# A change to a kernel

A Trainium2 kernel in raw Bass. Each change is traced through the code before it is run; then its result is given, and at the end why.

## The inputs

From the reference program:

~~~python
kernel_name = 'mk_lm_tower_d2_tok_ids256_r4_e459e1'
~~~

The reference program's inputs, by name, type and shape:

~~~text
x: int32 [8, 1024]
L0_tok_emb_table: float32 [256, 64]
L0_tok_W1: float32 [64, 128]
L0_tok_b1: float32 [64]
L0_tok_W2: float32 [64, 64]
L0_tok_b2: float32 [64]
L0_tok_gamma: float32 [64]
L0_tok_beta: float32 [64]
L0_attn_wq: float32 [512, 65]
L0_attn_wv: float32 [512, 65]
L0_attn_wk: float32 [8, 64]
L0_attn_fanout_w: float32 [64, 65]
L0_attn_a2a: int32 [255]
L0_ffn_W_gat: float32 [64, 16]
L0_ffn_att_src: float32 [4, 4]
L0_ffn_att_dst: float32 [4, 4]
L0_ffn_b_gat: float32 [16]
L0_ffn_ln_gamma: float32 [16]
L0_ffn_ln_beta: float32 [16]
L0_ffn_W1: float32 [4, 64, 128]
L0_ffn_b1: float32 [4, 128]
L0_ffn_W2: float32 [4, 128, 64]
L0_ffn_b2: float32 [4, 64]
L0_ffn_edge_index: int32 [2, 262144]
L1_attn_Wq: float32 [64, 64]
L1_attn_Wk: float32 [64, 64]
L1_attn_Wv: float32 [64, 64]
L1_ffn_router_w: float32 [8, 64]
L1_ffn_w1: float32 [8, 64, 64]
L1_ffn_b1: float32 [8, 64]
L1_ffn_w2: float32 [8, 64, 64]
L1_ffn_b2: float32 [8, 64]
~~~

## The kernel

This version passes the check below. Parts that the changes do not touch are left out, as marked.

~~~python
import concourse.bass as bass
from concourse import mybir
from concourse.alu_op_type import AluOpType as ALU
from contextlib import ExitStack
F32 = mybir.dt.float32
BF16 = mybir.dt.bfloat16
I32 = mybir.dt.int32
U8 = mybir.dt.uint8
F16 = mybir.dt.float16
ACT = mybir.ActivationFunctionType
AX = mybir.AxisListType
P = 128
BATCH, SEQ, D = 8, 1024, 64
NODES = BATCH * SEQ
TILES = NODES // P
EDGES = 262144
COLS = EDGES // P
KEY_BASE = 0x30000000
GH, GE = 4, 4
GF = GH * GE
# ... lines 21 to 25 left out
class Stage(ExitStack):
# ... lines 27 to 32 left out
    def sb(self, name, shape, dt=F32):
        return self.enter_context(self.nc.sbuf_tensor(self.tag + name, shape, dt))
    def ps(self, name, shape, dt=F32):
        return self.enter_context(self.nc.psum_tensor(self.tag + name, shape, dt))
    def sem(self, name):
        s = self.enter_context(self.nc.semaphore(self.tag + name))
        self.used.append(s)
        return s
# ... lines 41 to 45 left out
        def _(sp):
            for s in c.used:
                sp.sem_clear(s)
            c.used.clear()
class Done:
    def __init__(self, sem, base=0):
        self.sem, self.base, self.n = sem, base, 0
    def add(self, instruction, by=1):
        instruction.then_inc(self.sem, by)
        self.n += by
        return self.base + self.n
    def wait(self, engine):
        engine.wait_ge(self.sem, self.base + self.n)
# ... lines 59 to 76 left out
        def _(dve):
            dve.wait_ge(const_step, 2)
            nc.vector.tensor_copy(c.ident_b[:, :], c.ident[:, :])
            nc.vector.tensor_copy(c.upper_b[:, :], c.upper[:, :])
            nc.vector.tensor_copy(c.iota_b[:, :], c.iota_i[:, :])
            nc.vector.tensor_copy(c.part_f[:, :], c.part_i[:, :])
VOCAB, HEADS0, KEYS = 256, 8, 255
EPS = 1e-5
def load_all(engine, pairs, sem):
    for tile, array in pairs:
        engine.dma_start(tile, array).then_inc(sem, 16)
def on_every_partition(array, n):
    return array.rearrange("(o n) -> o n", o=1).to_broadcast([P, n])
class Norm:
# ... lines 91 to 95 left out
        self.inv = ctx.sb(name + "_inv", [P, T])
        self.var_ready = ctx.sem(name + "_var_ready")
        self.std_ready = ctx.sem(name + "_std_ready")
    def wide(self, stat):
        return stat[:, :].unsqueeze(2).to_broadcast([P, self.T, self.n])
    def centre(self, dve, done, x, centred, square, between=lambda: None):
# ... lines 102 to 126 left out
def token_tables(nc, c, w, tab_h, tab_x, tab_xt):
    with Stage(nc, c) as ctx:
        sb = ctx.sb
        sem = ctx.sem
# ... lines 131 to 133 left out
        centred, square = sb("centred", [P, 2, D]), sb("square", [P, 2, D])
        hid_ps = ctx.ps("hid_ps", [D, VOCAB])
        out_ps = ctx.ps("out_ps", [P, 2, D])
        xt_ps = ctx.ps("xt_ps", [D, VOCAB])
        loaded, hid_done, act_done, out_done, x_done, xt_done, step = map(
            sem, ("loaded", "hid_done", "act_done", "out_done", "x_done", "xt_done", "step"))
# ... lines 140 to 142 left out
            def _(sp):
                load_all(sp, [(emb_t[:, :], w["emb_t"]), (w1_t[:, :], w["tok_w1_t"]), (b1[:, :], w["tok_b1"]),
                              (w2_t[:, :], w["tok_w2_t"]), (gamma[:, :], on_every_partition(w["tok_gamma"], D)),
                              (beta[:, :], on_every_partition(w["tok_beta"], D))], loaded)
# ... lines 147 to 159 left out
            def _(act):
                act.wait_ge(loaded, 16 * 6)
                act.wait_ge(hid_done, 1)
                nc.scalar.activation(hid[0:D, :], hid_ps[:, :], ACT.Relu, bias=b1[:, 0:1]).then_inc(act_done, 1)
                n1.root(act)
                n2.root(act)
# ... lines 166 to 185 left out
class WordTiles:
    HALF, BLOCKS, PAIRS = 64, VOCAB // 64, HEADS0 // 2
# ... lines 188 to 190 left out
        sb = s.sb
# ... lines 192 to 202 left out
    def sum_gaps(self, pe, first, last):
        nc, HALF = self.nc, self.HALF
# ... lines 205 to 214 left out
        pair, block = row // 4, row % 4
# ... lines 216 to 227 left out
def word_projections(nc, c, w, tab_xt, t):
    HALF, BLOCKS, PAIRS = t.HALF, t.BLOCKS, t.PAIRS
    with Stage(nc, c) as ctx:
        sb, ps, sem = ctx.sb, ctx.ps, ctx.sem
# ... lines 232 to 236 left out
        loaded, consts, picked, q_done, q_read, k_done, v_done, v_read, keys_ready, step = map(
            sem, ("loaded", "consts", "picked", "q_done", "q_read", "k_done", "v_done", "v_read", "keys_ready", "step"))
        with nc.Block() as block:
            @block.sync
            def _(sp):
                load_all(sp, [(wq_t[:, :, :, :], w["wq_t"].rearrange("i (a h o) -> i a h o", a=PAIRS, h=2)),
                              (wv_t[:, :, :, :], w["wv_t"].rearrange("i (a h o) -> i a h o", a=PAIRS, h=2)),
                              (wk[:, :], w["wk_pairs"]), (t.fan_t[:, :], w["fan_t"]),
                              (t.fan_b[:, :], w["fan_t"][D:D + 1, :].to_broadcast([P, D]))], loaded)
            @block.gpsimd
            def _(pool):
                nc.gpsimd.memset(t.pick[:, :], 0.0)
                nc.gpsimd.iota(block_word_i[:, :], [[HALF, BLOCKS]], base=0, channel_multiplier=1).then_inc(consts, 1)
# ... lines 250 to 301 left out
            def _(act):
                act.wait_ge(keys_ready, 1)
                nc.scalar.mul(t.negkey[:, :], key[:, :, :].rearrange("p a u -> p (a u)"), -1.0)
def word_values(nc, c, w, tab_h, tab_x, t, words, chosen, chosen_table, plain_table, bounds):
    HALF, BLOCKS, PAIRS = t.HALF, t.BLOCKS, t.PAIRS
    with Stage(nc, c) as ctx:
        sb, ps, sem = ctx.sb, ctx.ps, ctx.sem
# ... lines 309 to 311 left out
        inv = sb("inv", [P, 2, HEADS0, BATCH])
# ... lines 313 to 319 left out
        cleared, e_ready, counted, weighed_ready, den_done, num_done, num_read, gate_in, gate_out, turn_in, turned, turn_out, step = map(
            sem, ("cleared", "e_ready", "counted", "weighed_ready", "den_done", "num_done", "num_read", "gate_in", "gate_out", "turn_in",
                  "turned", "turn_out", "step"))
        with nc.Block() as block:
            @block.gpsimd
            def _(pool):
                for h in range(2):
                    nc.gpsimd.memset(e[(1 - h) * HALF:(2 - h) * HALF, h], 0.0).then_inc(cleared, 1)
                bounds.gather(pool)
            @block.sync
            def _(sp):
                bounds.shift(sp)
            @block.scalar
            def _(act):
                for h in range(2):
                    r = slice(h * HALF, (h + 1) * HALF)
                    nc.scalar.activation(e[r, h].rearrange("p b a v -> p (b a) v"), t.dist[r, :, :], ACT.Exp).then_inc(e_ready, 1)
                act.wait_ge(gate_in, 1)
                nc.scalar.activation(gate[:, :, :, :], total[:, :, :, :], ACT.Exp, scale=-1.702).then_inc(gate_out, 1)
# ... lines 339 to 430 left out
KINDS_HI = 2 + 2 * BATCH
SPLITS, GROUPS, SLOTS = 3, 3, 6
CODE_BITS = 12
CODE_MID = 1472.0
GC = 16
COL_GROUPS = COLS // GC
NAME_UNITS = 2
def name_edges(nc, c, w, codes, lo_row, hi_row, wt):
    NH = NODES // P
    KEYS_A = 255
    with Stage(nc, c) as ctx:
        sb = ctx.sb
        table = sb("table", [P, NH], F16)
# ... lines 444 to 455 left out
        chosen = turns.sb("chosen", [P, SEQ // P])
        turn_ps = [turns.ps(f"turn_ps{j}", [P, COLS // 2], BF16) for j in range(4)]
        tok_ps, chosen_ps = turns.ps("tok_ps", [P, NH]), turns.ps("chosen_ps", [P, SEQ // P])
        loaded, src_in, made, step, codes_ready, tok_ready, names_ready, turned, turned_sb, tok_turned, counted, sent = (
            ctx.sem(s) for s in ("loaded", "src_in", "made", "step", "codes_ready", "tok_ready", "names_ready", "turned", "turned_sb",
                                 "tok_turned", "counted", "sent"))
        with turns, nc.Block() as block:
            @block.gpsimd
            def _(pool):
                nc.gpsimd.iota(place_i[:, :], [[1, SEQ]], base=0, channel_multiplier=0)
                nc.gpsimd.memset(named_i[:, :], -1).then_inc(made, 1)
# ... lines 467 to 495 left out
            def _(act):
                for n, tile in enumerate((lo_t, hi_t)):
                    for j in range(2):
                        act.wait_ge(turned, 2 * n + j + 1)
                        nc.scalar.copy(tile[:, j * COLS // 2:(j + 1) * COLS // 2], turn_ps[2 * n + j][:, :]).then_inc(turned_sb, 1)
# ... lines 501 to 548 left out
        hot = sb("hot", [P, 2, GC * P], F16)
        kept = sb("kept", [P, 2, GC * P // 2], F16)
        lo_in, hi_in = [ctx.sem(f"lo_in{j}") for j in range(4)], [ctx.sem(f"hi_in{j}") for j in range(4)]
        hot_ready, picked, kept_ready, told, read = (
            ctx.sem(s) for s in ("hot_ready", "picked", "kept_ready", "told", "read"))
# ... lines 554 to 617 left out
            def _(act):
                for band in range(COL_GROUPS // BAND):
                    wt.make_gaps(act, band * BAND * NAME_UNITS, (band + 1) * BAND * NAME_UNITS)
                    act.wait_ge(told, (band + 1) * BAND)
                    nc.scalar.copy(codes[:, band * BAND * GC:(band + 1) * BAND * GC],
                                   code_ps[band % 2][:, :, :, :].rearrange("p g s j -> p (g s j)")).then_inc(read, 1)
def sort_edges(nc, c, edge_index, codes, sorted_keys, wt):
# ... lines 625 to 627 left out
    with Stage(nc, c) as ctx:
        sb = ctx.sb
        dst, kind = sb("dst", [P, COLS], I32), sb("kind", [P, COLS], I32)
# ... lines 631 to 640 left out
        loaded, step, flipped, turned, evacuated, crossed = (
            ctx.sem(s) for s in ("loaded", "step", "flipped", "turned", "evacuated", "crossed"))
        with nc.Block() as block:
            @block.sync
            def _(sp):
                sp.dma_start(dst[:, :], edge_index[1].rearrange("(p c) -> p c", p=P)).then_inc(loaded, 16)
# ... lines 647 to 754 left out
BLOCKS = COLS // BLOCK
class Bounds:
    def __init__(self, nc, s, sorted_dst, start_i, end_i, empty):
        sb = s.sb
# ... lines 759 to 761 left out
        self.total, self.after, self.found = sb("total", [P, 1]), sb("after", [P, TILES]), sb("found", [P, TILES])
# ... lines 763 to 773 left out
    def bound_step(self, dve, n):
        v, got, half = self.nc.vector, self.got, slice(0, TILES // 2)
# ... lines 776 to 782 left out
        elif n in (2, 3):
            half = slice((n - 2) * TILES // 2, (n - 1) * TILES // 2)
            dve.wait_ge(self.counted, n - 1)
            v.tensor_reduce(self.count[:, half], got[:, half], AX.X, ALU.add).then_inc(self.counted, 1)
# ... lines 787 to 793 left out
        elif n == 8:
            dve.wait_ge(self.next_in, 16)
            dve.wait_ge(self.ended, 2)
            v.tensor_tensor(self.empty[:, :], self.after[:, :], self.start[:, :], ALU.is_equal).then_inc(self.ended, 1)
# ... lines 798 to 805 left out
def find_segments(nc, c, sorted_keys, bounds, start_rows, x_rows, not_first, minus_low, has_none):
    with Stage(nc, c) as ctx:
        sb = ctx.sb
# ... lines 809 to 815 left out
        earlier, change = sb("earlier", [P, 2, BLOCKS]), sb("change", [P, 2, BLOCKS], BF16)
# ... lines 817 to 822 left out
        names, filled, step, dst_ready, part_ready, shifted, kept, below_ready, matched = (
            ctx.sem(s) for s in ("names", "filled", "step", "dst_ready", "part_ready", "shifted", "kept", "below_ready", "matched"))
        with nc.Block() as block:
            @block.gpsimd
            def _(pool):
                nc.gpsimd.iota(node_i[:, :, :], [[1, TILES], [TILES, P]], base=0, channel_multiplier=0)
                nc.gpsimd.iota(mine_i[:, :], [[1, TILES]], base=0, channel_multiplier=TILES).then_inc(names, 1)
                nc.gpsimd.memset(zero_fill[:, :], 0.0).then_inc(filled, 1)
            @block.sync
            def _(sp):
# ... lines 833 to 842 left out
                for q in range(4):
                    sp.dma_start(x_rows[D:P].rearrange("d t n -> d (t n)")[:, q * COLS:(q + 1) * COLS], zero_fill[0:D, :]).then_inc(filled, 16)
                sp.wait_ge(filled, 1 + 16 * (GH + 4))
                sp.wait_ge(kept, 16)
            @block.tensor
            def _(pe):
                pe.wait_ge(below_ready, 1)
                for t in range(TILES):
                    for k in range(2):
                        nc.tensor.matmul(lead_ps[t // 16][:, t % 16], below[:, t], change[:, k], start=(k == 0), stop=(k == 1))
                    last = nc.tensor.matmul(which_ps[:, t:t + 1], below[:, t], ones_b[:, :], start=True, stop=True)
                last.then_inc(matched, 1)
                nc.tensor.matmul(total_ps[:, :], c.ones[:, :], valid[:, :], start=True, stop=True).then_inc(matched, 1)
# ... lines 856 to 908 left out
def load_words(nc, c, w, words, chosen):
    with Stage(nc, c) as ctx:
        sb = ctx.sb
# ... lines 912 to 917 left out
        loaded, made, named_loaded, names_ready, counted, step = (
            ctx.sem(n) for n in ("loaded", "made", "named_loaded", "names_ready", "counted", "step"))
        with nc.Block() as block:
            @block.gpsimd
            def _(pool):
                nc.gpsimd.iota(place_i[:, :], [[1, SEQ]], base=0, channel_multiplier=0)
                nc.gpsimd.memset(named_i[:, :], -1).then_inc(made, 1)
            @block.sync
            def _(sp):
                sp.dma_start(words_i[:, :], on_every_partition(w["tokens"], NODES)).then_inc(loaded, 16)
                sp.wait_ge(made, 1)
                with nc.allow_non_contiguous_dma(reason="255 words"):
                    sp.dma_start(named_i[:, 0:1], w["a2a"][0:P].rearrange("(p o) -> p o", o=1)).then_inc(named_loaded, 16)
                    sp.dma_start(named_i[0:KEYS - P, 1:2], w["a2a"][P:KEYS].rearrange("(p o) -> p o", o=1)).then_inc(named_loaded, 16)
            @block.vector
            def _(dve):
                done = Done(step)
# ... lines 935 to 939 left out
                for j in range(2):
                    last = nc.vector.tensor_scalar(names[:, j], place[:, :], named[:, j:j + 1], None, ALU.is_equal)
                last.then_inc(names_ready, 1)
                dve.wait_ge(counted, 1)
                nc.vector.tensor_copy(chosen[:, :].rearrange("p (a n) -> p a n", a=2), count_ps[:, :, :])
                dve.wait_ge(loaded, 16)
                nc.vector.tensor_copy(words[:, :], words_i[:, :])
            @block.tensor
            def _(pe):
                pe.wait_ge(names_ready, 1)
                for q in range(2):
                    for j in range(2):
# ... lines 952 to 993 stand in the diff
                    for half in range(2):
# ... lines 995 to 1013 stand in the diff
        staged, turned, read, go = (ctx.sem(n) for n in ("staged", "turned", "read", "go"))
        by_tile = node_t.rearrange("d (p t) -> d t p", t=TILES)
        with nc.Block() as block:
            @block.scalar
            def _(act):
                act.sem_inc(turned, 2)
                with act.Fori(0, TILES // T4 // 2) as i:
                    for half in range(2):
                        act.wait_ge(turned, 2 * i + (half + 1))
                        nc.scalar.copy(stage[:, half], by_tile[:, bass.ds(i * (2 * T4) + half * T4, T4)]).then_inc(staged, 1)
            @block.tensor
            def _(pe):
                with pe.Fori(0, TILES // T4 // 2) as i:
                    for half in range(2):
                        pe.wait_ge(staged, 2 * i + (half + 1))
                        pe.wait_ge(read, 2 * i + (half + 1))
                        pe.sem_inc(go, 1)
                        for k in range(T4):
                            last = nc.tensor.transpose(turn_ps[half][:, k], stage[:, half, k], c.ident[0:D, 0:D])
                        last.then_inc(turned, 1)
            @block.vector
            def _(dve):
                dve.sem_inc(read, 2)
                with dve.Fori(0, TILES // T4 // 2) as i:
                    for half in range(2):
                        dve.wait_ge(turned, 2 * i + (half + 3))
                        rows = h[:, bass.ds(i * (2 * T4) + half * T4, T4)]
                        if add:
                            nc.vector.tensor_tensor(rows, turn_ps[half][:, :, :], rows, ALU.add).then_inc(read, 1)
# ... lines 1043 to 1049 stand in the diff
        n = 0 if proj is None else proj.shape[2]
        centred, square = sb("centred", [P, TILES, D]), sb("square", [P, TILES, D])
        stage, stage_t = sb("stage", [P, 2, T4, D]), sb("stage_t", [D, 2, T4, P])
        w_sb = sb("w_sb", [D, max(n, 1)])
        turn_ps = [ctx.ps(f"turn_ps{j}", [D, T4, P]) for j in range(2)]
        proj_ps = [ctx.ps(f"proj_ps{j}", [P, T4, max(n, 1)]) for j in range(2)]
        loaded, step, staged, turned, added, staged_t, copied, projected, read, go = (
            ctx.sem(s) for s in
            ("loaded", "step", "staged", "turned", "added", "staged_t", "copied", "projected", "read", "go"))
        norm = Norm(nc, ctx, "norm", TILES, D)
        LOOPS = TILES // T4 // 4
        with nc.Block() as block:
            @block.sync
            def _(sp):
                if n:
                    sp.dma_start(w_sb[:, :], weight).then_inc(loaded, 16)
            @block.vector
            def _(dve):
                done = Done(step)
                norm.centre(dve, done, h[:, :, :], centred[:, :, :], square[:, :, :])
                dve.sem_inc(turned, 2)
                dve.sem_inc(added, 2)
                def normalise(i, u):
# ... lines 1073 to 1076 left out
                    nc.vector.tensor_tensor(stage[:, u % 2], centred[:, tiles],
                                            norm.inv[:, tiles].unsqueeze(2).to_broadcast([P, T4, D]), ALU.mult).then_inc(staged, 1)
# ... lines 1079 to 1081 left out
                def keep(i, u):
                    dve.wait_ge(projected, 4 * i + (u + 1))
                    nc.vector.tensor_copy(proj[:, bass.ds(i * (4 * T4) + u * T4, T4)], proj_ps[u % 2][:, :, :]).then_inc(read, 1)
# ... lines 1085 to 1091 left out
            def _(pe):
                def turn(i, u):
                    pe.wait_ge(staged, 4 * i + (u + 1))
                    pe.wait_ge(copied, 4 * i + (u + 1))
# ... lines 1096 to 1105 left out
                pe.sem_inc(copied, 2)
# ... lines 1107 to 1116 left out
            def _(act):
                norm.root(act)
                with act.Fori(0, LOOPS) as i:
                    for u in range(4):
                        act.wait_ge(turned, 4 * i + (u + 3))
                        if n:
                            nc.scalar.copy(stage_t[:, u % 2], turn_ps[u % 2][:, :, :]).then_inc(staged_t, 1)
                        nc.scalar.copy(x_t[:, bass.ds(i * (4 * T4) + u * T4, T4)], turn_ps[u % 2][:, :, :]).then_inc(copied, 1)
def experts(nc, c, x_t, gates, h, w1, b1, w2, b2):
    E = gates.shape[2]
    width = E * D // 4
    with Stage(nc, c) as ctx:
        sb = ctx.sb
# ... lines 1130 to 1135 left out
        loaded, hid_done, hid_read, y_done, y_read, go, scaled, summed, stored, padded = (
            ctx.sem(s) for s in
            ("loaded", "hid_done", "hid_read", "y_done", "y_read", "go", "scaled", "summed", "stored", "padded"))
        N = 2 * T4
        LOOPS = TILES // T4 // 2
        with nc.Block() as block:
            @block.sync
            def _(sp):
                load_all(sp, [(w1_sb[0:D, :, :], w1), (b1_sb[:, :], b1), (w2_sb[:, :, :], w2),
                              (b2_sb[:, :, :], b2.rearrange("(o e) d -> o e d", o=1).to_broadcast([P, E, D]))], loaded)
# ... lines 1146 to 1175 left out
            def _(act):
                act.wait_ge(loaded, 16 * 4)
                with act.Fori(0, LOOPS) as i:
                    for half in range(2):
                        for e in range(4):
                            act.wait_ge(hid_done, i * 8 + (half * 4 + e + 1))
                            nc.scalar.activation(hid[:, half, e], hid_ps[e][:, :, :], ACT.Gelu, bias=b1_sb[:, e:e + 1]).then_inc(hid_read, 1)
            @block.vector
            def _(dve):
                def add_bias(i, k):
                    dve.wait_ge(y_done, i * N + (k + 1))
                    dve.wait_ge(summed, i * N + (k + 1))
                    nc.vector.tensor_tensor(y[:, k % 4], y_ps[k % 2][:, :, :], b2_sb[:, :, :], ALU.add).then_inc(y_read, 1)
                def add_up(i, k):
                    dve.wait_ge(scaled, i * N + (k + 1))
                    dve.wait_ge(stored, i * N + (k + 1))
                    nc.vector.tensor_reduce(mix[:, k % 4], y[:, k % 4].rearrange("p e d -> p d e"), AX.X, ALU.add).then_inc(summed, 1)
                nc.vector.memset(w1_sb[D:P, :, :], 0.0).then_inc(padded, 1)
                nc.vector.memset(x_t[D:P, :, :], 0.0).then_inc(padded, 1)
# ... lines 1195 to 1203 left out
            def _(pool):
                def scale(i, k):
                    pool.wait_ge(y_read, i * N + (k + 3))
                    nc.gpsimd.tensor_tensor(y[:, k % 4], y[:, k % 4], gates[:, bass.ds(i * N + k, 1)].squeeze(1).unsqueeze(2).to_broadcast([P, E, D]),
                                            ALU.mult).then_inc(scaled, 1)
                def store(i, k):
                    tile = bass.ds(i * N + k, 1)
                    pool.wait_ge(summed, i * N + (k + 5))
# ... lines 1212 to 1219 left out
def top_two(nc, dve, done, score, gates, rank, top, exp_in, exp_out, act_ask, act_told, asked, between=lambda: None):
    E = score.shape[2]
    for e in range(E):
# ... lines 1223 to 1231 left out
        done.add(nc.vector.tensor_reduce(gates[:, :, e:e + 1], rank[:, :, :], AX.X, ALU.add))
        done.wait(dve)
    done.add(nc.vector.tensor_scalar(rank[:, :, :], gates[:, :, :], 2.0, None, ALU.is_lt))
    done.add(nc.vector.tensor_reduce(top[:, :], score[:, :, :], AX.X, ALU.max))
    done.wait(dve)
    nc.vector.tensor_tensor(exp_in[:, :, :], score[:, :, :], top[:, :].unsqueeze(2).to_broadcast([P, TILES, E]),
                            ALU.subtract).then_inc(act_ask, 1)
    between()
    dve.wait_ge(act_told, asked)
    done.add(nc.vector.tensor_tensor(gates[:, :, :], exp_out[:, :, :], rank[:, :, :], ALU.mult))
    done.wait(dve)
    done.add(nc.vector.tensor_reduce(top[:, :], gates[:, :, :], AX.X, ALU.add))
    done.wait(dve)
    done.add(nc.vector.reciprocal(top[:, :], top[:, :]))
# ... lines 1246 to 1282 stand in the diff
        loaded, step, normed, turned, copied, projected = (
            ctx.sem(s) for s in ("loaded", "step", "normed", "turned", "copied", "projected"))
        norm = Norm(nc, ctx, "norm", N, D)
        with nc.Block() as block:
            @block.sync
            def _(sp):
                sp.dma_start(gat_w[:, :], w["gat_w"]).then_inc(loaded, 16)
            @block.vector
            def _(dve):
                v = nc.vector
                done = Done(step)
# ... lines 1294 to 1301 stand in the diff
                done.add(v.tensor_copy(table[:, 0], proj))
                done.wait(dve)
                done.add(v.tensor_tensor(left, proj, table[:, 0], ALU.subtract))
                done.wait(dve)
                done.add(v.tensor_copy(table[:, 1], left))
                done.wait(dve)
                done.add(v.tensor_tensor(left, left, table[:, 1], ALU.subtract))
                done.wait(dve)
                done.add(v.tensor_copy(table[:, 2], left))
            @block.tensor
            def _(pe):
                pe.wait_ge(normed, 1)
                for n in range(N):
                    last = nc.tensor.transpose(turn_ps[n // 4][:, n % 4], x[:, n], c.ident[:, :])
                last.then_inc(turned, 1)
                pe.wait_ge(loaded, 16)
                pe.wait_ge(copied, 5)
                for n in range(N):
                    last = nc.tensor.matmul(proj_ps[:, n], x_t[:, n * P:(n + 1) * P], gat_w[:, :], start=True, stop=True)
                last.then_inc(projected, 1)
            @block.scalar
            def _(act):
                norm.root(act)
                act.wait_ge(turned, 1)
                for j in range(5):
                    m = min(4, N - 4 * j)
                    nc.scalar.copy(x_t[:, j * 4 * P:(j * 4 + m) * P].rearrange("d (a p) -> d a p", p=P), turn_ps[j][:, 0:m]).then_inc(copied, 1)
def lay_codes(nc, c, sorted_keys, code_row, masks):
    with Stage(nc, c) as ctx:
        sb = ctx.sb
# ... lines 1332 to 1335 left out
        step, ready, turned, copied, sent = (ctx.sem(s) for s in ("step", "ready", "turned", "copied", "sent"))
        with nc.Block() as block:
            @block.vector
            def _(dve):
# ... lines 1340 to 1345 left out
                v.tensor_copy(code[:, :], code_i[:, :]).then_inc(ready, 1)
# ... lines 1347 to 1351 left out
            def _(pe):
                pe.wait_ge(ready, 1)
                for j in range(4):
                    for i in range(4):
                        last = nc.tensor.transpose(turn_ps[j][:, i], code[:, (4 * j + i) * P:(4 * j + i + 1) * P], c.ident[:, :])
                    last.then_inc(turned, 1)
            @block.scalar
            def _(act):
                for j in range(4):
                    act.wait_ge(turned, j + 1)
                    nc.scalar.copy(code_t[:, j * 4 * P:(j + 1) * 4 * P].rearrange("l (a p) -> l a p", p=P), turn_ps[j][:, :, :]).then_inc(copied, 1)
            @block.sync
            def _(sp):
                sp.wait_ge(copied, 4)
                sp.dma_start(code_row.rearrange("(a l p) -> l a p", l=P, p=P), code_t[:, :].rearrange("l (a p) -> l a p", p=P)).then_inc(sent, 16)
                sp.wait_ge(sent, 16)
# ... lines 1368 to 1375 left out
def aggregate(nc, c, w, code_row, masks, table, not_first, minus_low, has_none, heads, start_i, start_rows, slot_rows, last_rows):
    with Stage(nc, c) as ctx:
        sb = ctx.sb
        code = sb("code", [P, AHEAD, GC * P], F16)
        code_name = sb("code_name", [P, GROUPS])
        hot = sb("hot", [P, 2, GROUPS, GC * P], BF16)
        square = sb("square", [P, 2, GC * P], BF16)
        minus_name = sb("minus_name", [P, 1])
        att = sb("att", [P, GF])
# ... lines 1385 to 1399 left out
        loaded, hot_ready, looked_up, slots_taken, taken, multiplied, step, ask, told, rows_ready, setup, squared, hot_by_act = (
# ... lines 1401 to 1406 left out
        with nc.Block() as block:
            @block.sync
            def _(sp):
                sp.dma_start(att[:, :], on_every_partition(w["att_src"], GF)).then_inc(loaded, 16)
                groups = code_row.rearrange("(g n) -> g n", n=GC * P)
                for g in range(COL_GROUPS):
                    if g >= AHEAD:
                        sp.wait_ge(hot_ready, (GROUPS - 1) * (g - AHEAD + 1))
# ... lines 1415 to 1420 left out
            def _(pe):
                def look_up(half, number):
                    pe.wait_ge(hot_ready, number * (GROUPS - 1) + (GROUPS - 1))
# ... lines 1424 to 1443 left out
                nc.tensor.transpose(back_ps, carry[:, 0:P], c.ident[0:GH, 0:GH]).then_inc(back, 1)
# ... lines 1445 to 1450 left out
            def _(pool):
                for t in range(TILES):
                    nc.gpsimd.indirect_dma_start(start_rows, bass.IndirectOffsetOnAxis(ap=start_i[:, t:t + 1], axis=0),
                                                 heads[:, t], None, bounds_check=EDGES - 1, oob_is_err=False).then_inc(sent, 16)
                pool.wait_ge(loaded, 16)
                for b in range(EDGE_BLOCKS):
# ... lines 1457 to 1459 left out
                    for j in range(2):
                        part = slice(j * EB // 2, (j + 1) * EB // 2)
                        pool.wait_ge(hot_ready, (GROUPS - 1) * min(edges_at(b) + j, COL_GROUPS))
# ... lines 1463 to 1465 left out
            def _(act):
# ... lines 1467 to 1469 left out
                def apart(g):
# ... lines 1471 to 1473 left out
                    nc.scalar.activation(square[:, g % 2], code[:, g % AHEAD], ACT.Square, bias=minus_name[:, 0:1]).then_inc(squared, 1)
                def together(g):
# ... lines 1476 to 1478 left out
                    nc.scalar.activation(hot[:, g % 2, GROUPS - 1], square[:, g % 2], ACT.Relu, scale=-1.0, bias=c.ones[:, 0:1]).then_inc(hot_by_act, 1)
# ... lines 1480 to 1615 left out
def finish_graph(nc, c, w, end_i, start_i, no_edges, proj, own_score, slot_rows, last_rows, has_none, gates, x_rows, h):
    with Stage(nc, c) as ctx:
        sb = ctx.sb
        sem = ctx.sem
        N8 = 8
        FIRST, FOR_POOL = 16, 24
        ACT_AFTER = (5, 6, 8)
        x_t, y = sb("x_t", [P, TILES, P]), sb("y", [P, TILES, GE, D])
# ... lines 1624 to 1646 left out
        mine, before = sb("mine", [P, TILES, OUT]), sb("before", [P, TILES, 2 * ROW])
# ... lines 1648 to 1650 left out
        inv = sb("inv", [P, TILES, GH])
        LATE = 48
        agg, centred, square = (y[:, LATE + 4 * j:LATE + 4 * j + 4].rearrange("p t e d -> p (t e d)").rearrange("p (t f) -> p t f", t=TILES)
# ... lines 1654 to 1656 left out
        loaded, step, part_ready, turned, lines_ready, ask, told, turned_back, back_ready = map(
            sem, ("loaded", "step", "part_ready", "turned", "lines_ready", "ask", "told", "turned_back", "back_ready"))
        hot_ready, hot_turned, hot_free, hot_t_ready, found, found_read, go = map(
            sem, ("hot_ready", "hot_turned", "hot_free", "hot_t_ready", "found", "found_read", "go"))
        mine_in = ctx.pool_sem("mine_in")
        norm = Norm(nc, ctx, "norm", TILES, GF)
        with nc.Block() as block:
            @block.sync
            def _(sp):
                sp.dma_start(x_t[:, :, :], x_rows).then_inc(x_in, 16)
                load_all(sp, [(w1_sb[0:D, :, :], w["ffn_w1"]), (b1_sb[:, :], w["ffn_b1"]), (w2_sb[:, :, :], w["ffn_w2"]),
                              (b2_sb[:, :, :], w["ffn_b2"].rearrange("(o e) d -> o e d", o=1).to_broadcast([P, GE, D]))], experts_in)
                load_all(sp, [(gain[:, 0], on_every_partition(w["gat_b"], GF)), (gain[:, 1], on_every_partition(w["ln_gamma"], GF)),
                              (gain[:, 2], on_every_partition(w["ln_beta"], GF))], loaded)
# ... lines 1671 to 1764 left out
            def _(dve):
# ... lines 1766 to 1854 left out
                def wide(x):
                    return x.unsqueeze(3).to_broadcast([P, TILES, GH, GE])
# ... lines 1857 to 1903 left out
                for n in range((TILES - FOR_POOL) // T4):
                    first = FOR_POOL + n * T4
# ... lines 1906 to 1918 left out
        sb = ctx.sb
        rank, top, sx = sb("rank", [P, TILES, E]), sb("top", [P, TILES]), sb("sx", [P, 2, TILES, E])
        step, ask, told = (ctx.sem(s) for s in ("step", "ask", "told"))
        with nc.Block() as block:
            @block.vector
            def _(dve):
                top_two(nc, dve, Done(step), logits, gates, rank, top, sx[:, 0], sx[:, 1], ask, told, 1)
            @block.scalar
            def _(act):
                act.wait_ge(ask, 1)
                nc.scalar.activation(sx[:, 1], sx[:, 0], ACT.Exp).then_inc(told, 1)
# ... lines 1930 to 1935 left out
        loaded, x_ready, in_done, in_read, go = map(ctx.sem, ("loaded", "x_ready", "in_done", "in_read", "go"))
        with nc.Block() as block:
            @block.sync
            def _(sp):
                load_all(sp, [(wqkv[:, j], w[n]) for j, n in enumerate(("l1_wq_t", "l1_wk_t", "l1_wv_t"))], loaded)
            @block.scalar
            def _(act):
                with act.Fori(0, BATCH // 2) as i:
                    for half in range(2):
                        act.wait_ge(in_read, i * 10 + (half * 5 + 1))
                        nc.scalar.copy(x[:, half].rearrange("d (p t) -> d t p", t=TILES),
                                       x_t[:, :, bass.ds(i * (2 * WIDE) + half * WIDE, WIDE)]).then_inc(x_ready, 1)
# ... lines 1948 to 1976 left out
def column_attention(nc, c, q, k, v, out_t):
    KT = SEQ // P
    MASK = -1e10
    with Stage(nc, c) as ctx:
        sb = ctx.sb
        sem = ctx.sem
        key = sb("key", [D, KT, P])
        value = sb("value", [P, KT, D])
        mask = sb("mask", [P, SEQ])
# ... lines 1986 to 1989 left out
        masked, key_ready, s_done, v_ready, step, peak_ready, exp_done, o_done, o_read, go = map(
            sem, ("masked", "key_ready", "s_done", "v_ready", "step", "peak_ready", "exp_done", "o_done", "o_read", "go"))
# ... lines 1992 to 1994 left out
        with nc.Block() as block:
            @block.gpsimd
            def _(pool):
                nc.gpsimd.tensor_copy(key[:, :, :], k[:, 0:SEQ].rearrange("d (m n) -> d m n", m=KT)).then_inc(key_ready, KT)
                nc.gpsimd.memset(mask[:, :], MASK).then_inc(masked, 1)
                pool.wait_ge(masked, 1)
                nc.gpsimd.affine_select(out=mask[:, :], in_=mask[:, :], compare_op=ALU.is_ge, fill=0.0, base=0,
                                        pattern=[[1, SEQ]], channel_multiplier=-1).then_inc(masked, 1)
                with pool.Fori(0, BATCH - 1) as s:
                    for m in range(KT):
                        pool.wait_ge(s_done, s * KT + (m + 1))
                        pool.sem_inc(go, 1)
                        nc.gpsimd.tensor_copy(key[:, m], k[:, bass.ds(s * SEQ + (SEQ + m * P), P)]).then_inc(key_ready, 1)
            @block.scalar
            def _(act):
# ... lines 2010 to 2013 left out
                def sentence(s, last):
# ... lines 2015 to 2019 left out
                    nc.scalar.copy(out_t[:, bass.ds(s * SEQ, SEQ)].rearrange("d (a n) -> d a n", a=2), o_ps[:, :, :]).then_inc(o_read, 1)
# ... lines 2021 to 2094 left out
        def sb(name, shape, dt=F32):
            return whole.enter_context(nc.sbuf_tensor(name, shape, dt))
        self.whole, self.stages, self.used = whole, 0, []
        self.ident, self.ident_b = sb("ident", [P, P]), sb("ident_b", [P, P], BF16)
# ... lines 2099 to 2101 left out
        self.part_i, self.part_f = sb("part_i", [P, 2], I32), sb("part_f", [P, 2])
# ... lines 2103 to 2106 left out
        def _(sp):
            sp.dma_start(target, source).then_inc(moved, 16)
            sp.wait_ge(moved, 16)
def build_tower(nc, w, out):
# ... lines 2111 to 2113 left out
    x_rows = dram("x_rows", (P, TILES, P))
    slot_rows = dram("slot_rows", (EDGES, OUT))
    lo_row, hi_row, code_row = dram("lo_row", (EDGES,), F16), dram("hi_row", (EDGES,), U8), dram("code_row", (EDGES,), F16)
    with ExitStack() as whole:
# ... lines 2118 to 2120 left out
        with Stage(nc, c) as s:
# ... lines 2122 to 2127 left out
            table = s.sb("table", [P, SPLITS, GROUPS, SLOTS, GF], BF16)
            proj, own_score = s.sb("proj", [P, TILES, GF]), s.sb("own_score", [P, TILES, GH])
            heads = s.sb("heads", [P, TILES, GH])
            with Stage(nc, c) as t:
                tab_h, tab_x, tab_xt = t.sb("tab_h", [P, 2, D]), t.sb("tab_x", [P, 2, D]), t.sb("tab_xt", [D + 1, VOCAB])
                words, chosen = t.sb("words", [P, NODES], BF16), t.sb("chosen", [P, SEQ])
                chosen_table, plain_table = t.sb("chosen_table", [P, 2, BATCH, D]), t.sb("plain_table", [P, 2, D])
                token_tables(nc, c, w, tab_h, tab_x, tab_xt)
                load_words(nc, c, w, words, chosen)
                with Stage(nc, c) as u:
                    bounds = Bounds(nc, u, sorted_dst, start_i, end_i, no_edges)
                    wt = WordTiles(nc, u)
                    word_projections(nc, c, w, tab_xt, wt)
                    with Stage(nc, c) as v:
                        sorted_keys = v.sb("sorted_keys", [P, COLS])
                        with Stage(nc, c) as z:
                            codes = z.sb("codes", [P, COLS])
                            name_edges(nc, c, w, codes, lo_row, hi_row, wt)
                            sort_edges(nc, c, w["edges"], codes, sorted_keys, wt)
                        lay_codes(nc, c, sorted_keys, code_row, masks)
# ... lines 2148 to 2162 stand in the diff
        with Stage(nc, c) as s:
            x_t, out_t = s.sb("x_t", [D, TILES, P]), s.sb("out_t", [D, NODES])
            norm_project(nc, c, h, x_t, None, None)
            with Stage(nc, c) as t:
                q, k = t.sb("q", [D, NODES]), t.sb("k", [D, NODES])
                v = t.sb("v", [P, BATCH, SEQ // P, D])
                project_columns(nc, c, w, x_t, q, k, v)
                column_attention(nc, c, q, k, v, out_t)
            to_nodes(nc, c, out_t[:, :], h, True)
        with Stage(nc, c) as s:
            x_t, gates = s.sb("x_t", [P, TILES, P]), s.sb("gates", [P, TILES, EXPERTS])
            logits = s.sb("logits", [P, TILES, EXPERTS])
            norm_project(nc, c, h, x_t[0:D, :, :], w["router_t"], logits, add_back=True)
            route(nc, c, logits, gates)
            experts(nc, c, x_t, gates, h, w["moe_w1"], w["moe_b1"], w["moe_w2"], w["moe_b2"])
# ... lines 2178 to 2232 left out
~~~

## The check

Each version is built for the chip and then run in the instruction-level simulator with its race detector on. The run must end, and the outputs must be finite and agree with the reference within bounds. A version can fail by a data race, a semaphore race, a deadlock, NaN or inf, wrong values, a read of memory that it has not written, or a refusal by the build. The simulator fills memory that was never written with NaN and refuses most reads of bytes that still belong to an earlier tile.

## Change 1, to the kernel above

~~~diff
--- before.py
+++ after.py
@@ -952,42 +952,75 @@
                         last = nc.tensor.matmul(count_ps[:, q], ones_b[:, :], names[:, j, q * (SEQ // 2):(q + 1) * (SEQ // 2)],
                                                 start=(j == 0), stop=(j == 1))
                 last.then_inc(counted, 1)
-def look_up(nc, c, words, chosen, chosen_table, plain_table, node_t):
+T4 = 4
+def look_up(nc, c, w, words, chosen, both, h, proj, own_score, heads, x_rows):
     HALF = SEQ // 2
+    PER = HALF // TILES
     with Stage(nc, c) as ctx:
         sb = ctx.sb
         is_named, not_named = sb("is_named", [P, SEQ]), sb("not_named", [P, SEQ])
         named_word, plain_word = sb("named_word", [P, SEQ]), sb("plain_word", [P, SEQ])
         hot = sb("hot", [P, 2, 2, 2, HALF])
-        node_ps = [ctx.ps(f"node_ps{j}", [D, HALF]) for j in range(2)]
-        step, hot_ready, hot_used, copied = (
-            ctx.sem(n) for n in ("step", "hot_ready", "hot_used", "copied"))
+        both_t = sb("both_t", [P, TILES, P])
+        out_w = sb("out_w", [P, GF + D])
+        att = sb("att", [P, 2, GF])
+        own, tmp = sb("own", [P, TILES, GH]), sb("tmp", [P, 2, TILES, GF])
+        node_ps = [ctx.ps(f"node_ps{j}", [P, HALF]) for j in range(2)]
+        out_ps = [ctx.ps(f"out_ps{j}", [P, T4, GF + D]) for j in range(4)]
+        step, hot_ready, hot_used, copied, loaded, att_in, weights_ready, given, proj_read, h_read, spilled, ready = (
+            ctx.sem(n) for n in ("step", "hot_ready", "hot_used", "copied", "loaded", "att_in", "weights_ready", "given", "proj_read",
+                                 "h_read", "spilled", "ready"))
         with nc.Block() as block:
+            @block.sync
+            def _(sp):
+                sp.wait_ge(weights_ready, 1)
+                sp.dma_start(out_w[0:D, 0:GF], w["gat_w"]).then_inc(loaded, 16)
+                load_all(sp, [(att[:, 0], on_every_partition(w["att_src"], GF)), (att[:, 1], on_every_partition(w["att_dst"], GF))], att_in)
+                sp.wait_ge(copied, 2 * BATCH)
+                sp.dma_start(x_rows[0:D], both_t[0:D]).then_inc(spilled, 16)
+                sp.wait_ge(spilled, 16)
             @block.vector
             def _(dve):
+                v = nc.vector
                 done = Done(step)
-                done.add(nc.vector.tensor_scalar(is_named[:, :], chosen[:, :], 1.0, None, ALU.min))
-                done.wait(dve)
-                done.add(nc.vector.tensor_scalar(not_named[:, :], is_named[:, :], -1.0, 1.0, ALU.mult, ALU.add))
+                done.add(v.memset(out_w[:, :], 0.0))
+                done.add(v.tensor_scalar(is_named[:, :], chosen[:, :], 1.0, None, ALU.min))
+                done.wait(dve)
+                v.tensor_copy(out_w[D:P, GF:GF + D], c.ident[D:P, D:P]).then_inc(weights_ready, 1)
+                done.add(v.tensor_scalar(not_named[:, :], is_named[:, :], -1.0, 1.0, ALU.mult, ALU.add))
                 done.wait(dve)
                 for s in range(BATCH):
                     x = words[:, s * SEQ:(s + 1) * SEQ]
                     if s:
                         dve.wait_ge(hot_ready, 2 * s)
                     for out, mask in ((named_word, is_named), (plain_word, not_named)):
-                        done.add(nc.vector.scalar_tensor_tensor(out[:, :], x, 1.0, mask[:, :], ALU.add, ALU.mult))
+                        done.add(v.scalar_tensor_tensor(out[:, :], x, 1.0, mask[:, :], ALU.add, ALU.mult))
                     done.wait(dve)
                     for out in (named_word, plain_word):
-                        done.add(nc.vector.tensor_scalar_add(out[:, :], out[:, :], -1.0))
+                        done.add(v.tensor_scalar_add(out[:, :], out[:, :], -1.0))
                     done.wait(dve)
                     for half in range(2):
                         if s:
                             dve.wait_ge(hot_used, 2 * (s - 1) + half + 1)
                         for kind, out in enumerate((named_word, plain_word)):
                             for j in range(2):
-                                last = nc.vector.tensor_scalar(hot[:, half, kind, j], out[:, half * HALF:(half + 1) * HALF],
-                                                               c.part_f[:, j:j + 1], None, ALU.is_equal)
+                                last = v.tensor_scalar(hot[:, half, kind, j], out[:, half * HALF:(half + 1) * HALF],
+                                                       c.part_f[:, j:j + 1], None, ALU.is_equal)
                         last.then_inc(hot_ready, 1)
+                for n in range(TILES // T4):
+                    dve.wait_ge(given, n + 1)
+                    v.tensor_copy(proj[:, n * T4:(n + 1) * T4], out_ps[n % 4][:, :, 0:GF]).then_inc(proj_read, 1)
+                dve.wait_ge(att_in, 32)
+                dve.wait_ge(proj_read, TILES // T4)
+                for k in range(2):
+                    done.add(v.tensor_tensor(tmp[:, k], proj[:, :, :], att[:, k].unsqueeze(1).to_broadcast([P, TILES, GF]), ALU.mult))
+                done.wait(dve)
+                v.tensor_reduce(own[:, :, :], tmp[:, 0].rearrange("p t (h e) -> p t h e", h=GH), AX.X, ALU.add).then_inc(ready, 1)
+                v.tensor_reduce(heads[:, :, :], tmp[:, 1].rearrange("p t (h e) -> p t h e", h=GH), AX.X, ALU.add).then_inc(ready, 1)
+                dve.wait_ge(ready, 2)
+                done.add(v.tensor_tensor(own_score[:, :, :], own[:, :, :], heads[:, :, :], ALU.add))
+                done.wait(dve)
+                v.scalar_tensor_tensor(own_score[:, :, :], own_score[:, :, :], 0.2, own_score[:, :, :], ALU.mult, ALU.max)
             @block.tensor
             def _(pe):
                 for s in range(BATCH):
@@ -995,19 +1028,33 @@
                         pe.wait_ge(hot_ready, 2 * s + half + 1)
                         if s:
                             pe.wait_ge(copied, 2 * (s - 1) + half + 1)
-                        for j in range(2):
-                            nc.tensor.matmul(node_ps[half][:, :], chosen_table[:, j, s], hot[:, half, 0, j], start=(j == 0), stop=False)
-                        for j in range(2):
-                            last = nc.tensor.matmul(node_ps[half][:, :], plain_table[:, j], hot[:, half, 1, j], start=False, stop=(j == 1))
+                        for kind, first in ((0, 2 + 2 * s), (1, 0)):
+                            for j in range(2):
+                                last = nc.tensor.matmul(node_ps[half][:, :], both[:, first + j].rearrange("p a d -> p (a d)"), hot[:, half, kind, j],
+                                                        start=(kind == 0 and j == 0), stop=(kind == 1 and j == 1))
                         last.then_inc(hot_used, 1)
+                pe.wait_ge(loaded, 16)
+                pe.wait_ge(weights_ready, 1)
+                pe.wait_ge(copied, 2 * BATCH)
+                for n in range(TILES // T4):
+                    if n >= 4:
+                        pe.wait_ge(proj_read, n - 3)
+                        pe.wait_ge(h_read, n - 3)
+                    for k in range(T4):
+                        last = nc.tensor.matmul(out_ps[n % 4][:, k], both_t[:, n * T4 + k], out_w[:, :], start=True, stop=True)
+                    last.then_inc(given, 1)
             @block.scalar
             def _(act):
                 for s in range(BATCH):
                     for half in range(2):
                         act.wait_ge(hot_used, 2 * s + half + 1)
-                        nc.scalar.copy(node_t[:, s * SEQ + half * HALF:s * SEQ + (half + 1) * HALF], node_ps[half][:, :]).then_inc(copied, 1)
+                        first = (2 * s + half) * PER
+                        nc.scalar.copy(both_t[:, :, first:first + PER].rearrange("d t p -> d p t"),
+                                       node_ps[half][:, :].rearrange("d (p t) -> d p t", t=TILES)).then_inc(copied, 1)
+                for n in range(TILES // T4):
+                    act.wait_ge(given, n + 1)
+                    nc.scalar.copy(h[:, n * T4:(n + 1) * T4], out_ps[n % 4][:, :, GF:GF + D]).then_inc(h_read, 1)
 def to_nodes(nc, c, node_t, h, add):
-    T4 = 4
     with Stage(nc, c) as ctx:
         stage = ctx.sb("stage", [D, 2, T4, P])
         turn_ps = [ctx.ps(f"turn_ps{j}", [P, T4, D]) for j in range(2)]
@@ -1043,7 +1090,6 @@
                         else:
                             nc.vector.tensor_copy(rows, turn_ps[half][:, :, :]).then_inc(read, 1)
 EXPERTS = 8
-T4 = 4
 def norm_project(nc, c, h, x_t, weight, proj, add_back=False):
     with Stage(nc, c) as ctx:
         sb = ctx.sb
@@ -1246,37 +1292,12 @@
     done.wait(dve)
     done.add(nc.vector.tensor_tensor(gates[:, :, :], gates[:, :, :], top[:, :].unsqueeze(2).to_broadcast([P, TILES, E]), ALU.mult))
     done.wait(dve)
-def head_scores(nc, c, w, proj, own_score, heads, x_t, x_rows):
-    with Stage(nc, c) as ctx:
-        sb = ctx.sb
-        att = sb("att", [P, 2, GF])
-        own, tmp = sb("own", [P, TILES, GH]), sb("tmp", [P, 2, TILES, GF])
-        loaded, spilled, step, ready = (ctx.sem(s) for s in ("loaded", "spilled", "step", "ready"))
-        with nc.Block() as block:
-            @block.sync
-            def _(sp):
-                load_all(sp, [(att[:, 0], on_every_partition(w["att_src"], GF)), (att[:, 1], on_every_partition(w["att_dst"], GF))], loaded)
-                sp.dma_start(x_rows, x_t).then_inc(spilled, 16)
-                sp.wait_ge(spilled, 16)
-            @block.vector
-            def _(dve):
-                done = Done(step)
-                dve.wait_ge(loaded, 32)
-                for k in range(2):
-                    done.add(nc.vector.tensor_tensor(tmp[:, k], proj[:, :, :], att[:, k].unsqueeze(1).to_broadcast([P, TILES, GF]), ALU.mult))
-                done.wait(dve)
-                nc.vector.tensor_reduce(own[:, :, :], tmp[:, 0].rearrange("p t (h e) -> p t h e", h=GH), AX.X, ALU.add).then_inc(ready, 1)
-                nc.vector.tensor_reduce(heads, tmp[:, 1].rearrange("p t (h e) -> p t h e", h=GH), AX.X, ALU.add).then_inc(ready, 1)
-                dve.wait_ge(ready, 2)
-                done.add(nc.vector.tensor_tensor(own_score[:, :, :], own[:, :, :], heads, ALU.add))
-                done.wait(dve)
-                nc.vector.scalar_tensor_tensor(own_score[:, :, :], own_score[:, :, :], 0.2, own_score[:, :, :], ALU.mult, ALU.max)
-def kind_table(nc, c, w, chosen_table, plain_table, table):
+def kind_table(nc, c, w, chosen_table, plain_table, table, both):
     N = KINDS_HI
     with Stage(nc, c) as ctx:
         sb = ctx.sb
         gat_w = sb("gat_w", [D, GF])
-        feats, square, x = sb("feats", [P, N, D]), sb("square", [P, N, D]), sb("x", [P, N, D])
+        x, feats, square = both[:, :, 0], both[:, :, 1], sb("square", [P, N, D])
         x_t, rest = sb("x_t", [D, N * P]), sb("rest", [P, N, GF])
         turn_ps = [ctx.ps(f"turn_ps{j}", [D, 4, P]) for j in range(5)]
         proj_ps = ctx.ps("proj_ps", [P, N, GF])
@@ -1294,8 +1315,8 @@
                 done.add(v.tensor_copy(feats[:, 0:2], plain_table[:, :, :]))
                 done.add(v.tensor_copy(feats[:, 2:N].rearrange("p (b a) d -> p a b d", a=2), chosen_table[:, :, :, :]))
                 done.wait(dve)
-                norm.centre(dve, done, feats[:, :, :], x[:, :, :], square[:, :, :])
-                v.tensor_tensor(x[:, :, :], x[:, :, :], norm.wide(norm.inv), ALU.mult).then_inc(normed, 1)
+                norm.centre(dve, done, feats, x, square[:, :, :])
+                v.tensor_tensor(x, x, norm.wide(norm.inv), ALU.mult).then_inc(normed, 1)
                 dve.wait_ge(projected, 1)
                 proj = proj_ps[:, :, :].rearrange("p (g s) f -> p g s f", g=GROUPS)
                 left = rest[:, :, :].rearrange("p (g s) f -> p g s f", g=GROUPS)
@@ -2148,15 +2169,9 @@
                         find_segments(nc, c, sorted_keys, bounds, start_rows, x_rows, not_first, minus_low, has_none)
                     word_values(nc, c, w, tab_h, tab_x, wt, words, chosen, chosen_table, plain_table, bounds)
                 clear_semaphores(nc, c)
-                kind_table(nc, c, w, chosen_table, plain_table, table)
-                with Stage(nc, c) as u:
-                    node_t = u.sb("node_t", [D, NODES])
-                    look_up(nc, c, words, chosen, chosen_table, plain_table, node_t)
-                    to_nodes(nc, c, node_t[:, :], h, False)
-            with Stage(nc, c) as t:
-                x_t = t.sb("x_t", [D, TILES, P])
-                norm_project(nc, c, h, x_t, w["gat_w"], proj)
-                head_scores(nc, c, w, proj, own_score, heads[:, :, :], x_t[:, :, :], x_rows[0:D])
+                both = t.sb("both", [P, KINDS_HI, 2, D])
+                kind_table(nc, c, w, chosen_table, plain_table, table, both)
+                look_up(nc, c, w, words, chosen, both, h, proj, own_score, heads, x_rows)
             aggregate(nc, c, w, code_row, masks, table, not_first, minus_low, has_none, heads, start_i, start_rows, slot_rows, last_rows)
             finish_graph(nc, c, w, end_i, start_i, no_edges, proj, own_score, slot_rows, last_rows, has_none, gates, x_rows, h)
         clear_semaphores(nc, c)
~~~

### Trace

1. The diff, in order.
- `T4 = 4` moves up above `look_up`.
- `look_up` takes `both`, `h`, `proj`, `own_score`, `heads`, `x_rows`. It adds SBUF `both_t`, `out_w`, `att`, `own`, `tmp`; PSUM `node_ps` [P,512] x2 and `out_ps` [P,4,80] x4; and eight new semaphores.
- New SP block: loads `gat_w` and `att`, spills `x_rows[0:D]`.
- DVE: builds `out_w`, evacuates `proj`, computes the head scores.
- PE: selects 128-wide rows from `both`, then runs 64 matmuls against `out_w`.
- ACT: stores transposed tiles into `both_t`, then evacuates `h`.
- `to_nodes` loses its local `T4`; `head_scores` goes.
- `kind_table` keeps `x` and `feats` as slices of `both`.
- The driver drops `node_t`, the first `to_nodes`, the first `norm_project` and `head_scores`.

2. Does `both` hold the right rows? It is [P,18,2,64]: `x, feats = both[:, :, 0], both[:, :, 1]`, each [P,18,64]. `feats[:, 0:2]` takes the plain table. `feats[:, 2:N].rearrange("p (b a) d -> p a b d", a=2)` puts `chosen_table[:, a, b]` at row 2+2b+a. PE uses `first + j` with first = 2+2s for kind 0 and 0 for kind 1. For s=0 these are rows 2,3 and 0,1; for s=7, rows 16,17, the last of 18. The indices agree with the old `chosen_table[:, j, s]` and `plain_table[:, j]`.

3. Is every byte of `both` written before PE reads it? `feats` is filled by the two copies. `x` is the centred output of `norm.centre`, then multiplied in place for all 18 rows. `x[:, n]` on the slice is [P,64], as the transpose needs. The body of `centre` is left out; it receives operands of the same shape as before, `feats` and `x` with row pitch 128 instead of 64. `kind_table` closes its Block before `look_up` starts, and the kernel already passes last writes that nothing waits for (`table[:, 2]`, `own_score`) between stages that way.

4. Is normalising before the lookup equivalent? `named_word` is the word or -1, and `plain_word` the reverse, so exactly one hot entry over both kinds and both j is 1 for each node. The product selects one row: the normalised row in output partitions 0-63 and the raw row in 64-127. The norm is per row over D, so norm-then-select equals select-then-norm, in fp32 as before.

5. Accumulation. `start=(kind == 0 and j == 0)`, `stop=(kind == 1 and j == 1)`: four matmuls, one start and one stop. Output is [128,512] fp32 = 2048 B, one bank. The moving operand is 512 columns, the stationary 128x128. Legal.

6. Layout of `both_t`. PER = 512/64 = 8. For (s=0, half=0) first is 0; for (3,1) it is 56; for (7,1) it is 120 and ends at 128. The destination `"d t p -> d p t"` is [128,8,64]; the source `"d (p t) -> d p t"` with t=64 is [128,8,64]. A node is p*64+t, the same as `by_tile` in `to_nodes`. Sixteen writes cover all 128 columns of all 64 tiles, on all 128 partitions.

7. `out_w`. The memset and `is_named` bring step to 2, and `done.wait(dve)` waits for 2, so the memset has landed before the identity copy to rows 64-127, columns 16-79. The copy raises `weights_ready`; SP waits for it before writing rows 0-63, columns 0-15, so the DMA cannot be overwritten by the memset. PE waits `loaded` 16 and `weights_ready` 1. `c.ident[D:P, D:P]` is a 64x64 identity starting at partition 64, as does its output. The product gives `proj` in columns 0-15 and the raw row in 16-79.

8. `out_ps` ring. PE at n=4 waits `proj_read` 1 and `h_read` 1, meaning trip 0 was evacuated by both readers; at n=10, 7, the evacuation of trip 6, same slot 2; at n=15, 12, trip 11, slot 3. `given` reaches 16; DVE and ACT wait n+1. Each slot is guarded against both readers.

9. Banks: `out_ps` is 320 fp32 = 1280 B. If tensors were packed without padding, slots would share and straddle banks. `to_nodes` has two 1024 B tensors where PE fills one while DVE reads the other under two-deep waits, and that code passes with bank conflicts checked. That points to a bank per tensor, though the allocator itself is not printed. Two plus four is six of eight banks. Four start=True matmuls in a bank clear bits, not data, and none accumulates afterwards.

10. Do two engines touch one bank at once? After `given` n+1, DVE runs `v.tensor_copy(proj..., out_ps[n % 4][:, :, 0:GF])` and ACT runs `nc.scalar.copy(h..., out_ps[n % 4][:, :, GF:GF + D])`. Nothing orders these two reads. The Trainium skill's PSUM page says a ScalarE read with a VectorE read of one bank and quadrant raises PSUM_COLLISION on silicon, even at disjoint columns. This is a real hardware hazard. As a race on data it is read against read, with no byte changed; whether the simulator's bank check includes two readers is not shown by the printed lines. This stays open.

11. Deadlock? PE's second phase needs `copied` 16, which ACT reaches from `hot_used` 16, from DVE's `hot_ready` 16. DVE enters the `given` loop only after its last `hot_ready`. ACT enters its second loop after `copied` 16. SP's loads precede its `copied` wait. DVE's `att_in` 32 is the total of two DMAs, so no partial count can pass. No cycle.

12. Score tail. DVE waits `proj_read` 16 on its own copies before reading `proj`, `done` before `tmp` is reduced, `ready` 2 before the add, and `done` before the in-place last step. These are the removed `head_scores` instructions with the same shapes.

13. Spill. SP waits `copied` 16, sends `both_t[0:D]` ([64,64,128]) to `x_rows[0:D]`, then waits `spilled` 16. `find_segments` zeroes only `x_rows[D:P]`. `h` is fully written, 16 trips of 4 tiles, by ACT.

14. Space. `look_up` now has 16 + 16 + 32 + 8 + 1 KiB plus 448 B, and `both` 9 KiB, against 64 KiB with `node_t`: about 18.5 KiB more. The left-out allocations prevent a full sum, but `finish_graph` alone holds 96 KiB in `x_t` and `y`, and `look_up` starts after the sorting buffers are released. Semaphores between the clears fall.

15. Weighing. Indices, layout, accumulation, ordering and slot reuse all close. The riskiest new access is the unordered pair of ACT and DVE reads of one `out_ps` bank; each is ordered against PE by `given`, `proj_read` and `h_read`, but not against the other. If the detector counts two readers, the failure is a data race by bank conflict; otherwise a pass is expected. The forecast leans to a pass, with that doubt kept.

Verdict before the run: it passes the check (chance of passing: 69 in 100).

### Result

The version failed with a data race.

~~~text
PsumBankConflict: PSUM bank conflict (core 0): Activation READ(s17_out_ps0) and the earlier DVE READ(s17_out_ps0) both use PSUM bank 2, partitions 0-31, and nothing orders them: the earlier instruction is DVE instruction #1322 and engine Activation is only synchronized with DVE instructions through #1321.
Prior Instruction I-10993 : DVE TensorCopy wait:S[s17_given]>=1 out=[dt.float32@s2_proj_set:[[1024, 128], [1, 64]]] in=[dt.float32@s17_out_ps0_set:[[320, 128], [80, 4], [1, 16]]]  update:S[s17_proj_read]++1
Current Instruction I-11257 : ACT TensorCopy wait:S[s17_given]>=1 out=[dt.float32@h_set:[[4096, 128], [1, 256]]] in=[dt.float32@s17_out_ps0_set+16:[[320, 128], [80, 4], [1, 64]]]  update:S[s17_h_read]++1
~~~

## Trying a fix

Step 10 found this fault: DVE #1322 reads s17_out_ps0 for proj, ACT I-11257 reads it for h, both after s17_given>=1, in bank 2. A repair can order each such pair; proj_read already counts the DVE reads, so ACT can wait for it.

~~~diff
--- before.py
+++ after.py
@@ -1054,4 +1054,5 @@
                 for n in range(TILES // T4):
                     act.wait_ge(given, n + 1)
+                    act.wait_ge(proj_read, n + 1)
                     nc.scalar.copy(h[:, n * T4:(n + 1) * T4], out_ps[n % 4][:, :, GF:GF + D]).then_inc(h_read, 1)
 def to_nodes(nc, c, node_t, h, add):
~~~

ACT's read n now follows DVE's read n. DVE's read n+4 of that bank follows ACT's read n through h_read, the PE's wait and given; reads between use other banks. DVE's copies wait only for given, so no cycle appears, and proj_read rises on DVE alone. No memory or semaphore is added. A fault hidden behind this first one, in the score tail or the values, is the remaining risk. Chance of passing: 89 in 100.

The patched version passed the check.

The run bears out that ordering the two readers of each `out_ps` slot ends the conflict, and the check found no second fault behind it; the patched version was not run on a chip. The patch cures the fault and keeps the whole change. It gives up the overlap of DVE's `proj` copy with ACT's `h` copy of the same trip, and ACT's running ahead of DVE; ACT's copy may still overlap DVE's copies of later trips in other slots. No other printed place needs mending.

## Why change 1 failed

The deciding rule is the Trainium skill's PSUM page: a ScalarE read and a VectorE read of one bank and quadrant collide, at disjoint columns too. In the old `look_up` and `to_nodes` each PSUM tile had one reader: ACT for `node_ps`, DVE for `turn_ps`.

The page measured this pairing on trn2: an error status, and mostly wrong data. The failing version can therefore give wrong results on a chip; the runs shown here are in the simulator.

The trace in hindsight. The trace's forecast of a pass was wrong, though step 10 found the exact pair. It held that "whether the simulator's bank check includes two readers is not shown by the printed lines" and left the point open. Step 15 turned that doubt into a pass.

The printed check does not name bank conflicts, but step 9 itself took them as checked, and the PSUM page defines the conflict with "reads against reads included". Step 10's phrase "read against read, with no byte changed" holds for ordinary data races, but the bank rule is the one that applies here.

Step 15's claim that "ordering" closes is false: step 10 had left the two readers unordered. Step 8 holds for PE against each reader.

Step 9's one bank per tensor agrees with the message: bank 2 for `out_ps0` fits after two `node_ps` banks.

To carry over. When a change splits the evacuation of one PSUM tile between ScalarE and VectorE, check that the two readers are themselves ordered, directly or through a chain of waits. Unordered, a ScalarE read and a VectorE read of one bank and quadrant conflict even at disjoint columns, so a common wait on the matmul is not enough.
